# A change to a kernel

A Trainium2 kernel in Tile for eight cores. Each change is traced through the code before it is run; then its result is given, and at the end why.

## The inputs

From the reference program:

~~~python
kernel_name = 'mk_adj_resnorm_d4_adj_64_a9a1d7'
~~~

The reference program's inputs, by name, type and shape, before any split over the cores:

~~~text
x: bfloat16 [8, 2048, 64]
adj: bfloat16 [2048, 2048]
L0_gnn_embedding: bfloat16 [2048, 16]
L0_gnn_weight: bfloat16 [16, 3, 64, 64]
L0_gnn_bias: bfloat16 [16, 64]
L1_gnn_net_params: bfloat16 [8192]
L2_gnn_weight_self: bfloat16 [64, 64]
L2_gnn_weight_neighbor: bfloat16 [64, 64]
L2_gnn_bias: bfloat16 [64]
L3_gnn_weight: bfloat16 [320, 64]
L3_gnn_bias: bfloat16 [64]
~~~

## The kernel

This version passes the check below.

~~~python
import concourse.bass as bass
import concourse.tile as tile
from concourse import mybir
BF = mybir.dt.bfloat16
F32 = mybir.dt.float32
ALU = mybir.AluOpType
ACT = mybir.ActivationFunctionType
BL = (4, 4, 4, 2, 1, 1)
ET = mybir.EngineType
EPS = 1e-5
def input_shard_spec():
    return {"x": (("core_a", "core_b", "hbm"), None, None)}
def kernel(tc, ins, outs):
    nc = tc.nc
    x, adj = ins["x"], ins["adj"]
    emb, w0, b0 = ins["L0_gnn_embedding"], ins["L0_gnn_weight"], ins["L0_gnn_bias"]
    w1 = ins["L1_gnn_net_params"]
    w2s, w2n, b2 = ins["L2_gnn_weight_self"], ins["L2_gnn_weight_neighbor"], ins["L2_gnn_bias"]
    w3, b3 = ins["L3_gnn_weight"], ins["L3_gnn_bias"]
    out = outs[0]
    def bc(ap, axis, n):
        shape = list(ap.shape)
        shape.insert(axis, n)
        return ap.unsqueeze(axis).to_broadcast(shape)
    with tc.tile_pool(name="const", bufs=1) as cp, \
         tc.tile_pool(name="data", bufs=1) as dp, \
         tc.tile_pool(name="work", bufs=3) as wp, \
         tc.tile_pool(name="small", bufs=4) as sp, \
         tc.tile_pool(name="psum", bufs=1, space=bass.MemoryType.PSUM) as pp:
        def mm(o, lhsT, rhs, start):
            nc.tensor.matmul(o, lhsT, rhs, start=start, stop=True, skip_group_check=True)
        def v64(ps):
            return ps.rearrange("p (t f) -> p t f", f=64)
        def big(name):
            return pp.tile([128, 512], F32, tag="big", bufs=5, name=name)
        def wk(name, dt=F32, n=512):
            return pp.tile([128, n], dt, tag="wk", bufs=3, name=name)
        xc = cp.tile([128, 16, 2, 64], BF, name="xc")
        ec = cp.tile([128, 16, 128], BF, name="ec")
        nc.sync.dma_start(ec[:, :, 0:16], emb.rearrange("(t p) d -> p t d", p=128))
        nc.sync.dma_start(xc[:, :, 0, :], x[0].rearrange("(t p) f -> p t f", p=128))
        W = cp.tile([128, 8, 3, 64], BF, name="W")
        Rx = cp.tile([128, 64], BF, name="Rx")
        Re = cp.tile([128, 64], BF, name="Re")
        bt = cp.tile([16, 64], BF, name="bt")
        AT = cp.tile([128, 16, 2048], BF, name="AT")
        xT2 = cp.tile([128, 2048], BF, name="xT2")
        eT = cp.tile([128, 2048], BF, name="eT")
        w0v = w0.rearrange("(j h) k i o -> h k i j o", h=2)
        def loadW(k):
            for h in range(2):
                nc.sync.dma_start(W[h * 64:(h + 1) * 64, :, k, :], w0v[h][k])
        def loadA(k):
            r = slice(b0s[k] * 128, (b0s[k] + BL[k]) * 128)
            nc.sync.dma_start_transpose(AT[:, :, r], adj[r, :])
        b0s = [sum(BL[:k]) for k in range(len(BL))]
        warm = cp.tile([128, 128], BF, name="warm")
        nc.vector.memset(warm[:], 0.0)
        nc.vector.memset(ec[:, 0:8, 16:128], 0.0)
        nc.gpsimd.memset(ec[:, 8:16, 16:128], 0.0)
        loadW(0)
        loadW(2)
        nc.sync.dma_start(bt[:], b0[:, :])
        loadA(0)
        loadW(1)
        for k in range(1, len(BL)):
            loadA(k)
        BD = cp.tile([128, 7, 128], BF, name="BD")
        raw = cp.tile([128, 7, 64], BF, name="raw")
        w1v = w1.rearrange("(l f g) -> f l g", l=2, f=64)
        w3v = w3.rearrange("(k i) o -> i k o", k=5)
        braw = cp.tile([128, 2, 64], BF, name="braw")
        ident = cp.tile([128, 128], BF, name="ident")
        nc.vector.memset(ident[:], 0.0)
        Sel = cp.tile([128, 8, 2, 64], BF, name="Sel")
        nc.vector.memset(Sel[:], 0.0)
        eps = cp.tile([128, 1], F32, name="eps")
        nc.vector.memset(eps[:], EPS)
        wsq = cp.tile([128, 1], F32, name="wsq")
        nc.scalar.activation(wsq[:], eps[:], ACT.Sqrt)
        nc.gpsimd.affine_select(out=ident[:], in_=ident[:], compare_op=ALU.not_equal, fill=1.0,
                                base=0, pattern=[[-1, 128]], channel_multiplier=1)
        nc.gpsimd.affine_select(out=Sel[:], in_=Sel[:], compare_op=ALU.not_equal, fill=1.0, base=0,
                                pattern=[[-2, 8], [-1, 2], [0, 64]], channel_multiplier=1)
        nc.vector.memset(BD[:], 0.0)
        for h in range(2):
            s = slice(h * 64, (h + 1) * 64)
            nc.sync.dma_start(BD[s, 0:2, s], w1v)
            nc.sync.dma_start(raw[s, 0, :], w2n[:, :])
            nc.sync.dma_start(raw[s, 1, :], w2s[:, :])
            nc.sync.dma_start(raw[s, 2:7, :], w3v)
        nc.sync.dma_start(braw[0:1, 0, :], b2[None, :])
        nc.sync.dma_start(braw[0:1, 1, :], b3[None, :])
        def centre(eng, dst, src, S, axis, n):
            eng.scalar_tensor_tensor(dst, bc(S, axis, 64), -1.0 / 64, src, ALU.mult, ALU.add)
        Wx = cp.tile([128, 8, 64], BF, name="Wx")
        Wm = cp.tile([128, 8, 64], BF, name="Wm")
        Wa = cp.tile([128, 8, 64], BF, name="Wa")
        Wd = wp.tile([128, 8, 64], F32, tag="Wd", bufs=1, name="Wd")
        Sw = cp.tile([128, 3, 8], F32, name="Sw")
        Sb = cp.tile([128, 1], F32, name="Sb")
        AX = mybir.AxisListType.X
        def prepR():
            nc.vector.memset(Rx[:], 0.0)
            nc.vector.memset(Re[:], 0.0)
            nc.vector.tensor_scalar(Rx[0:64, :], ident[0:64, 0:64], -1.0 / 64, None, ALU.add)
            nc.vector.tensor_reduce(Sb[0:16, :], bt[:], AX, ALU.add)
            nc.vector.scalar_tensor_tensor(Re[0:16, :], Sb[0:16, :].to_broadcast([16, 64]), -1.0 / 64,
                                           bt[:], ALU.mult, ALU.add)
        def prepWx():
            nc.vector.tensor_tensor(Wd[:], W[:, :, 0, :], W[:, :, 2, :], ALU.subtract)
            nc.vector.tensor_reduce(Sw[:, 0, :], Wd[:], AX, ALU.add)
            centre(nc.vector, Wx[:], Wd[:], Sw[:, 0, :], 2, 8)
        def prepW(k, dst):
            nc.vector.tensor_reduce(Sw[:, k, :], W[:, :, k, :], AX, ALU.add)
            centre(nc.vector, dst[:], W[:, :, k, :], Sw[:, k, :], 2, 8)
        pre = cp.tile([128, 5, 64], F32, name="pre")
        Sp = cp.tile([128, 5], F32, name="Sp")
        Sr = cp.tile([128, 2], F32, name="Sr")
        brow = cp.tile([128, 2, 4, 64], BF, name="brow")
        ones = cp.tile([128, 128], BF, name="ones")
        def prepRest():
            eng = nc.gpsimd
            for h in range(2):
                s = slice(h * 64, (h + 1) * 64)
                eng.tensor_copy(pre[s, 0, :], raw[s, 0, :])
                eng.tensor_tensor(pre[s, 1, :], raw[s, 1, :], ident[s, s], ALU.add)
                eng.tensor_tensor(pre[s, 3, :], raw[s, 3, :], raw[s, 5, :], ALU.add)
                eng.tensor_tensor(pre[s, 4, :], raw[s, 4, :], raw[s, 6, :], ALU.add)
                eng.tensor_tensor(pre[s, 2, :], raw[s, 2, :], pre[s, 4, :], ALU.subtract)
                eng.tensor_tensor(pre[s, 2, :], pre[s, 2, :], ident[s, s], ALU.add)
                eng.tensor_tensor(pre[s, 4, :], pre[s, 4, :], pre[s, 4, :], ALU.add)
            eng.memset(brow[:], 0.0)
            eng.memset(ones[:], 0.0)
            eng.memset(ones[0:1, :], 1.0)
            nc.vector.tensor_reduce(Sp[:], pre[:], AX, ALU.add)
            nc.vector.tensor_reduce(Sr[0:1, :], braw[0:1], AX, ALU.add)
            for h in range(2):
                s = slice(h * 64, (h + 1) * 64)
                centre(nc.vector, BD[s, 2:7, s], pre[s], Sp[s], 2, 5)
            for k in range(2):
                nc.vector.scalar_tensor_tensor(brow[0:1, k], bc(Sr[0:1, k:k + 1].to_broadcast([1, 64]), 1, 4),
                                               -1.0 / 64, bc(braw[0:1, k], 1, 4), ALU.mult, ALU.add)
        E = cp.tile([128, 8, 2048], BF, name="E")
        Ax = dp.tile([128, 16, 2, 64], BF, name="Ax")
        x1 = dp.tile([128, 16, 64], BF, name="x1")
        x2 = dp.tile([128, 16, 64], BF, name="x2")
        x3 = dp.tile([128, 16, 128], BF, name="x3")
        z = dp.tile([128, 16, 64], BF, name="z")
        u = [dp.tile([128, 16, 64], BF, name="u%d" % i) for i in range(4)]
        r3 = z
        xo = dp.tile([128, 4, 256], BF, name="xo")
        xT_2 = dp.tile([128, 16, 128], BF, name="xT_2")
        xT_3 = dp.tile([128, 2048], BF, name="xT_3")
        nc.gpsimd.memset(x3[:, :, 64:128], 0.0)
        ev = E[:, 0:4, :].rearrange("p a b -> p (a b)").rearrange("p (r q) -> p r q", r=8)
        def flat(ap):
            return ap.rearrange("p a b -> p (a b)")
        def ln_stats(ps):
            ss = sp.tile([128, 4], F32, tag="ss", name="ss")
            rs = sp.tile([128, 4], F32, tag="rs", name="rs")
            for t in range(4):
                jk = sp.tile([128, 64], BF, tag="jk", name="jk")
                nc.scalar.activation(jk[:], ps[:, t, :], ACT.Square, scale=0.125,
                                     accum_out=ss[:, t:t + 1])
            return ss, rs
        def ln_apply(ps, dst, st):
            ss, rs = st
            nc.scalar.activation(ss[:], ss[:], ACT.Sqrt, bias=eps[:])
            nc.vector.reciprocal(rs[:], ss[:])
            nc.vector.tensor_tensor(dst, ps, bc(rs[:], 2, 64), ALU.mult)
        def ln_full(y, dst):
            st = sp.tile([128, 4, 6], F32, tag="st", name="st")
            ag = sp.tile([128, 4, 2], F32, tag="ag", name="ag")
            rs = sp.tile([128, 4], F32, tag="rs", name="rs")
            for t in range(4):
                nc.vector.bn_stats(st[:, t, :], y[:, t, :])
            for t in range(4):
                nc.vector.bn_aggr(ag[:, t, :], st[:, t, :])
            nc.scalar.activation(rs[:], ag[:, :, 1], ACT.Sqrt, bias=eps[:])
            nc.vector.reciprocal(rs[:], rs[:])
            nm = sp.tile([128, 4], F32, tag="nm", name="nm")
            nc.vector.scalar_tensor_tensor(nm[:], ag[:, :, 0], -1.0, rs[:], ALU.mult, ALU.mult)
            for t in (0, 1):
                nc.scalar.activation(dst[:, t, :], y[:, t, :], ACT.Identity,
                                     scale=rs[:, t:t + 1], bias=nm[:, t:t + 1])
            nc.gpsimd.tensor_scalar(dst[:, 2, :], y[:, 2, :], ag[:, 2, 0:1], rs[:, 2:3],
                                    ALU.subtract, ALU.mult)
            nc.vector.tensor_scalar(dst[:, 3, :], y[:, 3, :], ag[:, 3, 0:1], rs[:, 3:4],
                                    ALU.subtract, ALU.mult)
        def trblock(src, b, dstT):
            dv = wp.tile([128, 2, 128], BF, tag="xTb", name="xTb") if dstT is None else dstT[:, 2 * b:2 * b + 2, :]
            pt = wk("pt", BF, 256)
            for pr in range(2):
                t = b * 4 + pr * 2
                nc.tensor.transpose(pt[:, pr * 128:(pr + 1) * 128], flat(src[:, t:t + 2, :]), ident[:])
            nc.scalar.copy(dv[:, :, :], pt[:].rearrange("p (a q) -> p a q", q=128))
            return dv
        def projblock(dv, w, udst, b):
            pu = wk("pu")
            for pr in range(2):
                mm(pu[:, pr * 128:(pr + 1) * 128], dv[:, pr, :], BD[:, w, :], pr == 0)
            nc.scalar.copy(udst[:, b * 4:(b + 1) * 4, :], v64(pu[:, 0:256]))
        def dupT(src, n, name):
            pt = wk("pd")
            for t in range(n):
                mm(pt[:, t * 128:(t + 1) * 128], flat(src(t)), ident[:], t == 0)
            o = wp.tile([128, 512], BF, tag="dT", bufs=4, name=name)
            nc.scalar.copy(o[:, 0:n * 128], pt[:, 0:n * 128])
            return o[:, 0:n * 128]
        def newY():
            return wp.tile([128, 8, 512], BF, tag="Y", bufs=4, name="Y")
        def ymul(Y, src, T0, n, cuts=((0, 2, 1), (2, 8, 0))):
            s = slice(T0 * 128, (T0 + n) * 128)
            q = slice((T0 % 4) * 128, (T0 % 4 + n) * 128)
            for (lo, hi, pool) in cuts:
                eng = nc.gpsimd if pool else nc.vector
                eng.tensor_tensor(Y[:, lo:hi, q], E[:, lo:hi, s], bc(src, 1, hi - lo), ALU.mult)
        out0 = []
        def o0g(g):
            return out0[g % 2][:, (g // 2) * 256:(g // 2 + 1) * 256]
        def o0(T):
            return o0g(T // 4)[:, (T % 4) * 64:(T % 4 + 1) * 64]
        def ymm(Y, T0, n, wt):
            for T in range(T0, T0 + n):
                for j in range(8):
                    mm(o0(T), Y[:, j, (T % 4) * 128:(T % 4 + 1) * 128], wt[:, j, :], False)
        def xmm(Y, T):
            st = T in (0, 4)
            if st:
                out0.append(big("out0"))
            mm(o0(T), xT2[:, T * 128:(T + 1) * 128], Rx[:], st)
            mm(o0(T), eT[:, T * 128:(T + 1) * 128], Re[:], False)
            ymm(Y, T, 1, Wx)
        def tr4(src, g, dst):
            pa = wk("pa", BF, 512)
            for t in range(4):
                nc.tensor.transpose(pa[:, t * 128:(t + 1) * 128], src(g * 4 + t), ident[:])
            nc.vector.tensor_copy(dst[:, g * 512:(g + 1) * 512], pa[:])
        def etr(g):
            tr4(lambda t: ec[:, t, :], g, eT)
        def xtr(g):
            tr4(lambda t: flat(xc[:, t]), g, xT2)
        def egroup(g, fill):
            gs = slice(g * 512, (g + 1) * 512)
            xs = xT2[:, gs]
            Y = newY()
            for j in range(8):
                pb = big("pe") if j % 4 == 3 else wk("pe")
                mm(pb[:], flat(Sel[:, j]), eT[:, gs], True)
                if j == 0:
                    if g < 2:
                        etr(2 + g)
                    xtr(g)
                if j == 5 or (j == 2 and g % 2):
                    nc.vector.tensor_copy(E[:, j, gs], pb[:])
                else:
                    nc.scalar.copy(E[:, j, gs], pb[:])
                if j == 1:
                    ymul(Y, xs, g * 4, 4, ((0, 1, 1), (1, 2, 1)))
                if j in (3, 5, 7):
                    lo, hi = {3: (2, 4), 5: (4, 6), 7: (6, 8)}[j]
                    ymul(Y, xs, g * 4, 4, ((lo, hi, 0),))
                if j % 2 == 1 and fill:
                    fill.pop(0)()
            return Y
        def hop1(k):
            ph = wk("hop1")
            n = BL[k]
            for t in range(n):
                T = b0s[k] + t
                for m in range(16):
                    mm(ph[:, t * 64:(t + 1) * 64], AT[:, m, T * 128:(T + 1) * 128], xc[:, m, 0, :],
                       t == 0 and m == 0)
            nc.scalar.copy(Ax[:, b0s[k]:b0s[k] + n], bc(v64(ph[:, 0:n * 64]), 2, 2))
        def dup1(k, Y, cuts=((0, 2, 1), (2, 8, 0))):
            d = dupT(lambda t: Ax[:, b0s[k] + t], BL[k], "AxT")
            ymul(Y, d, b0s[k], BL[k], cuts)
        hop2 = []
        def h2(T, ms):
            hb = T // 8
            st = len(hop2) <= hb
            if st:
                hop2.append(big("hop2"))
            for m in ms:
                mm(hop2[hb][:, (T % 8) * 64:(T % 8 + 1) * 64], AT[:, m, T * 128:(T + 1) * 128],
                   Ax[:, m, 0, :], st)
                st = False
        def hop2old(k):
            for T in range(b0s[k], b0s[k] + BL[k] if k else 0):
                h2(T, range(b0s[k]))
        def hop2new(k):
            for T in range(b0s[k] + BL[k]):
                h2(T, range(b0s[k], b0s[k] + BL[k]))
        def AAxT(g):
            AAx = wp.tile([128, 4, 2, 64], BF, tag="AAx", bufs=4, name="AAx")
            hv = v64(hop2[g // 2][:, (g % 2) * 256:(g % 2 + 1) * 256])
            nc.scalar.activation(AAx[:], bc(hv, 2, 2), ACT.Copy, scale=2.0)
            return AAx
        man = tc.manual_schedule(engines={ET.PE, ET.DVE, ET.Activation, ET.Pool})
        man.__enter__()
        pw = wk("warm")
        for i in range(30):
            mm(pw[:, 0:128], warm[:], warm[:], i == 0)
        etr(0)
        etr(1)
        nc.vector.tensor_copy(xc[:, :, 1, :], xc[:, :, 0, :])
        Yx = [egroup(0, [])]
        prepR()
        prepWx()
        def fills(g):
            return [lambda T=T: xmm(Yx[g], T) for T in range(g * 4, g * 4 + 4)]
        Yx.append(egroup(1, fills(0)))
        Yx.append(egroup(2, fills(1)))
        Yx.append(egroup(3, fills(2)))
        Y1 = []
        def block(k, mid, np=None):
            hop1(k)
            hop2old(k)
            for fn in mid:
                fn()
            if k < 4:
                Y1.append(newY())
            if k < 3:
                dup1(k, Y1[k])
            else:
                dup1(k, Y1[3], ((0, 8, 0),))
            hop2new(k)
        f3 = fills(3)
        block(0, f3[0:2])
        f3[2]()
        f3[3]()
        prepW(1, Wm)
        ymm(Y1[0], 0, 4, Wm)
        block(1, [])
        prepW(2, Wa)
        ymm(Y1[1], 4, 4, Wm)
        block(2, [])
        ymm(Y1[2], 8, 2, Wm)
        block(3, [])
        ymm(Y1[2], 10, 2, Wm)
        block(4, [])
        ymm(Y1[3], 12, 2, Wm)
        block(5, [])
        ORDER = [(0, 0), (0, 1), (0, 2), (0, 3), (1, 0), (1, 1), (1, 2), (2, 0), (3, 0),
                 (1, 3), (2, 1), (3, 1), (2, 2), (3, 2), (2, 3), (3, 3)]
        events = {}
        clock = [0]
        def at(i, fn):
            events.setdefault(i, []).append(fn)
        def run_events():
            for fn in events.pop(clock[0], []):
                fn()
        def hop(src, pre, post, perm=False):
            acc = [None] * 4
            cnt = [0] * 4
            def half(nb):
                return acc[nb][:, 0:256]
            for (mb, nb) in ORDER:
                run_events()
                st = False
                if acc[nb] is None:
                    acc[nb] = big("acc")
                    st = True
                if mb == 0 and pre is not None:
                    pre(nb, half(nb), st)
                    st = False
                for nt in range(4):
                    T = nb * 4 + nt
                    if perm:
                        cols = bass.ds(nb * 512 + nt, 128, step=4)
                    else:
                        cols = slice(T * 128, (T + 1) * 128)
                    for mt in range(4):
                        m = mb * 4 + mt
                        mm(half(nb)[:, nt * 64:(nt + 1) * 64], AT[:, m, cols], src[:, m, :], st)
                        st = False
                cnt[nb] += 1
                if cnt[nb] == 4:
                    post(nb, half(nb))
                clock[0] += 1
        def later(i, src, b, dstT, w, udst, gap=1):
            box = []
            at(i, lambda: box.append(trblock(src, b, dstT)))
            at(i + gap, lambda: projblock(box[0], w, udst, b))
        Y2, dT2 = [], []
        def d2(aa):
            dT2.append(dupT(lambda t: aa[:, t], 4, "AAT"))
        def y2(g, cuts=((0, 2, 1), (2, 8, 0))):
            Y2.append(newY())
            ymul(Y2[g], dT2[g], g * 4, 4, cuts)
        def lnx(g, st):
            ln_apply(v64(o0g(g)), x1[:, g * 4:(g + 1) * 4, :], st)
        def stats(g):
            return ln_stats(v64(o0g(g)))
        one = ((0, 1, 1), (1, 8, 0))
        a0 = AAxT(0)
        d2(a0)
        a1 = AAxT(1)
        a2 = AAxT(2)
        d2(a1)
        a3 = AAxT(3)
        ymm(Y1[3], 14, 2, Wm)
        d2(a2)
        d2(a3)
        y2(0)
        y2(1)
        y2(2, one)
        ymm(Y2[0], 0, 4, Wa)
        st0 = stats(0)
        lnx(0, st0)
        y2(3, one)
        ymm(Y2[1], 4, 4, Wa)
        st1 = stats(1)
        lnx(1, st1)
        b0v = trblock(x1, 0, None)
        ymm(Y2[2], 8, 4, Wa)
        projblock(b0v, 0, u[0], 0)
        st2 = stats(2)
        lnx(2, st2)
        b1v = trblock(x1, 1, None)
        def blk3():
            ymm(Y2[3], 12, 4, Wa)
            lnx(3, stats(3))
        at(0, lambda: projblock(b1v, 0, u[0], 1))
        at(1, blk3)
        later(3, x1, 2, None, 0, u[0])
        later(6, x1, 3, None, 0, u[0])
        prepRest()
        def post1a(nb, ps):
            nc.scalar.activation(z[:, nb * 4:(nb + 1) * 4, :], v64(ps), ACT.Relu)
            later(clock[0] + 3, z, nb, None, 1, u[1])
        hop(u[0], None, post1a)
        def post1b(nb, ps):
            y = wp.tile([128, 4, 64], F32, tag="y", name="y")
            nc.vector.scalar_tensor_tensor(y[:], v64(ps), 0.0, x1[:, nb * 4:(nb + 1) * 4, :],
                                           ALU.max, ALU.add)
            ln_full(y, x2[:, nb * 4:(nb + 1) * 4, :])
            later(clock[0] + 6, x2, nb, xT_2, 2, u[2])
        hop(u[1], None, post1b)
        def pre2(nb, ps, st):
            mm(ps, ones[:], flat(brow[:, 0]), st)
        def post2(nb, ps):
            for pr in range(2):
                mm(ps[:, pr * 128:(pr + 1) * 128], xT_2[:, 2 * nb + pr, :], BD[:, 3, :], False)
            st = ln_stats(v64(ps))
            ln_apply(v64(ps), x3[:, nb * 4:(nb + 1) * 4, 0:64], st)
            def tr3():
                pt = wk("pt", BF, 512)
                for t in range(4):
                    nc.tensor.transpose(pt[:, t * 128:(t + 1) * 128], x3[:, nb * 4 + t, :], ident[:])
                nc.vector.tensor_copy(xT_3[:, nb * 512:(nb + 1) * 512], pt[:])
            def pj3():
                pu = wk("pu")
                for t in range(4):
                    mm(pu[:, t * 64:(t + 1) * 64], xT_3[:, nb * 512 + t * 128:nb * 512 + (t + 1) * 128],
                       BD[:, 6, 0:64], t == 0)
                nc.scalar.copy(u[3][:, nb * 4:(nb + 1) * 4, :], v64(pu[:, 0:256]))
            at(clock[0] + 5, tr3)
            at(clock[0] + 6, pj3)
        hop(u[2], pre2, post2)
        def post3a(nb, ps):
            for t in range(4):
                mm(ps[:, t * 64:(t + 1) * 64], xT_3[:, nb * 512 + t * 128:nb * 512 + (t + 1) * 128],
                   BD[:, 5, 0:64], False)
            nc.scalar.copy(r3[:, nb * 4:(nb + 1) * 4, :], v64(ps))
        hop(u[3], None, post3a)
        def pre3(nb, ps, st):
            mm(ps, ones[:], flat(brow[:, 1]), st)
            for t in range(4):
                mm(ps[:, t * 64:(t + 1) * 64], xT_3[:, bass.ds(nb * 512 + t, 128, step=4)], BD[:, 4, 0:64], False)
        def post3b(nb, ps):
            st = ln_stats(v64(ps))
            ln_apply(v64(ps), v64(xo[:, nb, :]), st)
        hop(r3, pre3, post3b, perm=True)
        man.__exit__(None, None, None)
        with tc.collective(replica_groups=[list(range(8))], shared_outs=[ev], sems=4) as cc:
            for b in range(4):
                s = slice(b * 256, (b + 1) * 256)
                cc.remote_dma_broadcast_einops(ev[:, :, s], xo[:, b, :],
                                               remote_sem=cc.sems[b], repeat="R p f -> S p R f")
            for b in range(4):
                s = slice(b * 256, (b + 1) * 256)
                cc.wait_inc(cc.sems[b], 16, acquire=[ev[:, :, s]])
                o = out[:, b * 512:(b + 1) * 512, :].rearrange("r (p j) f -> p r (j f)", j=4)
                nc.sync.dma_start(o, ev[:, :, s])
~~~

## The check

Each version is built for the chip and then run in the instruction-level simulator with its race detector on. The run must end, and the outputs must be finite and agree with the reference within bounds. A version can fail by a data race, a semaphore race, a deadlock, NaN or inf, wrong values, a read of memory that it has not written, or a refusal by the build. The simulator fills memory that was never written with NaN and refuses most reads of bytes that still belong to an earlier tile. Tile gives a tile its slot at its first write; tiles of one tag take their slots in the order in which the code first writes them, while other ready work may be reordered; a deadlock over slots is found when the kernel is built. The race detector takes semaphore waits and drains, with what follows from them, as order. Queue order serves between TensorE's matmuls and transposes, except in the row-tile case below; on another engine it does not order a compute instruction's write after an earlier compute instruction's read, whatever the distance. It also counts as data races, when nothing orders them, two engines on one PSUM bank and 32-partition quadrant, reads included; two matmuls from different row tiles of one tiling mode into one bank and quadrant; and two Pool instructions in which different Q7 cores both read or both write the same 16 partitions, the cores being counted from each operand's start partition. A wait on an engine's compute instruction covers its earlier compute instructions. Most reads of SBUF or PSUM bytes last written under another tensor's name are refused, padding included.

## Change 1, to the kernel above

~~~diff
--- before.py
+++ after.py
@@ -56,6 +56,8 @@
         b0s = [sum(BL[:k]) for k in range(len(BL))]
         warm = cp.tile([128, 128], BF, name="warm")
         nc.vector.memset(warm[:], 0.0)
+        nc.vector.memset(Rx[:], 0.0)
+        nc.vector.memset(Re[:], 0.0)
         nc.vector.memset(ec[:, 0:8, 16:128], 0.0)
         nc.gpsimd.memset(ec[:, 8:16, 16:128], 0.0)
         loadW(0)
@@ -101,8 +103,6 @@
         Sb = cp.tile([128, 1], F32, name="Sb")
         AX = mybir.AxisListType.X
         def prepR():
-            nc.vector.memset(Rx[:], 0.0)
-            nc.vector.memset(Re[:], 0.0)
             nc.vector.tensor_scalar(Rx[0:64, :], ident[0:64, 0:64], -1.0 / 64, None, ALU.add)
             nc.vector.tensor_reduce(Sb[0:16, :], bt[:], AX, ALU.add)
             nc.vector.scalar_tensor_tensor(Re[0:16, :], Sb[0:16, :].to_broadcast([16, 64]), -1.0 / 64,
@@ -150,8 +150,8 @@
         u = [dp.tile([128, 16, 64], BF, name="u%d" % i) for i in range(4)]
         r3 = z
         xo = dp.tile([128, 4, 256], BF, name="xo")
-        xT_2 = dp.tile([128, 16, 128], BF, name="xT_2")
-        xT_3 = dp.tile([128, 2048], BF, name="xT_3")
+        xT_2 = E[:, 4, :].rearrange("p (a b) -> p a b", b=128)
+        xT_3 = E[:, 5, :]
         nc.gpsimd.memset(x3[:, :, 64:128], 0.0)
         ev = E[:, 0:4, :].rearrange("p a b -> p (a b)").rearrange("p (r q) -> p r q", r=8)
         def flat(ap):
@@ -209,7 +209,7 @@
             nc.scalar.copy(o[:, 0:n * 128], pt[:, 0:n * 128])
             return o[:, 0:n * 128]
         def newY():
-            return wp.tile([128, 8, 512], BF, tag="Y", bufs=4, name="Y")
+            return wp.tile([128, 8, 512], BF, tag="Y", bufs=5, name="Y")
         def ymul(Y, src, T0, n, cuts=((0, 2, 1), (2, 8, 0))):
             s = slice(T0 * 128, (T0 + n) * 128)
             q = slice((T0 % 4) * 128, (T0 % 4 + n) * 128)
@@ -241,38 +241,37 @@
             tr4(lambda t: ec[:, t, :], g, eT)
         def xtr(g):
             tr4(lambda t: flat(xc[:, t]), g, xT2)
-        def egroup(g, fill):
+        def egroup(g, fill, dv):
             gs = slice(g * 512, (g + 1) * 512)
             xs = xT2[:, gs]
             Y = newY()
             for j in range(8):
                 pb = big("pe") if j % 4 == 3 else wk("pe")
                 mm(pb[:], flat(Sel[:, j]), eT[:, gs], True)
-                if j == 0:
-                    if g < 2:
-                        etr(2 + g)
-                    xtr(g)
-                if j == 5 or (j == 2 and g % 2):
+                if j in dv:
                     nc.vector.tensor_copy(E[:, j, gs], pb[:])
                 else:
                     nc.scalar.copy(E[:, j, gs], pb[:])
+                for fn in fill.get(j, []):
+                    fn()
                 if j == 1:
                     ymul(Y, xs, g * 4, 4, ((0, 1, 1), (1, 2, 1)))
                 if j in (3, 5, 7):
-                    lo, hi = {3: (2, 4), 5: (4, 6), 7: (6, 8)}[j]
-                    ymul(Y, xs, g * 4, 4, ((lo, hi, 0),))
-                if j % 2 == 1 and fill:
-                    fill.pop(0)()
+                    ymul(Y, xs, g * 4, 4, ((j - 1, j + 1, 0),))
             return Y
+        def hop1t(k, t, ph):
+            T = b0s[k] + t
+            for m in range(16):
+                mm(ph[:, t * 64:(t + 1) * 64], AT[:, m, T * 128:(T + 1) * 128], xc[:, m, 0, :],
+                   t == 0 and m == 0)
+        def hop1e(k, ph):
+            n = BL[k]
+            nc.scalar.copy(Ax[:, b0s[k]:b0s[k] + n], bc(v64(ph[:, 0:n * 64]), 2, 2))
         def hop1(k):
             ph = wk("hop1")
-            n = BL[k]
-            for t in range(n):
-                T = b0s[k] + t
-                for m in range(16):
-                    mm(ph[:, t * 64:(t + 1) * 64], AT[:, m, T * 128:(T + 1) * 128], xc[:, m, 0, :],
-                       t == 0 and m == 0)
-            nc.scalar.copy(Ax[:, b0s[k]:b0s[k] + n], bc(v64(ph[:, 0:n * 64]), 2, 2))
+            for t in range(BL[k]):
+                hop1t(k, t, ph)
+            hop1e(k, ph)
         def dup1(k, Y, cuts=((0, 2, 1), (2, 8, 0))):
             d = dupT(lambda t: Ax[:, b0s[k] + t], BL[k], "AxT")
             ymul(Y, d, b0s[k], BL[k], cuts)
@@ -292,10 +291,13 @@
         def hop2new(k):
             for T in range(b0s[k] + BL[k]):
                 h2(T, range(b0s[k], b0s[k] + BL[k]))
-        def AAxT(g):
+        def AAxT(g, dve=False):
             AAx = wp.tile([128, 4, 2, 64], BF, tag="AAx", bufs=4, name="AAx")
-            hv = v64(hop2[g // 2][:, (g % 2) * 256:(g % 2 + 1) * 256])
-            nc.scalar.activation(AAx[:], bc(hv, 2, 2), ACT.Copy, scale=2.0)
+            hv = bc(v64(hop2[g // 2][:, (g % 2) * 256:(g % 2 + 1) * 256]), 2, 2)
+            if dve:
+                nc.vector.tensor_scalar(AAx[:], hv, 2.0, None, ALU.mult)
+            else:
+                nc.scalar.activation(AAx[:], hv, ACT.Copy, scale=2.0)
             return AAx
         man = tc.manual_schedule(engines={ET.PE, ET.DVE, ET.Activation, ET.Pool})
         man.__enter__()
@@ -305,43 +307,48 @@
         etr(0)
         etr(1)
         nc.vector.tensor_copy(xc[:, :, 1, :], xc[:, :, 0, :])
-        Yx = [egroup(0, [])]
-        prepR()
-        prepWx()
-        def fills(g):
-            return [lambda T=T: xmm(Yx[g], T) for T in range(g * 4, g * 4 + 4)]
-        Yx.append(egroup(1, fills(0)))
-        Yx.append(egroup(2, fills(1)))
-        Yx.append(egroup(3, fills(2)))
-        Y1 = []
-        def block(k, mid, np=None):
+        def xm(T):
+            return lambda: xmm(Yx[T // 4], T)
+        Yx, Y1 = [], []
+        def prep0():
+            prepWx()
+            prepR()
+        Yx.append(egroup(0, {0: [lambda: etr(2), lambda: xtr(0), lambda: xtr(1)], 1: [prep0]}, ()))
+        Yx.append(egroup(1, {0: [lambda: etr(3)], 3: [lambda: xtr(2)], 5: [xm(0)], 7: [xm(1)]}, (2, 5)))
+        h0 = []
+        def h1first():
+            h0.append(big("hop1"))
+            hop1t(0, 0, h0[0])
+        Yx.append(egroup(2, {1: [lambda: xtr(3), xm(2)], 3: [xm(3)], 5: [h1first],
+                             7: [lambda: hop1t(0, 1, h0[0])]}, (2, 5)))
+        Yx.append(egroup(3, {1: [lambda: hop1t(0, 2, h0[0])],
+                             3: [lambda: hop1t(0, 3, h0[0]), lambda: hop1e(0, h0[0])],
+                             5: [xm(4)], 7: [xm(5)]}, (2, 5)))
+        def newY1(k):
+            if k < 4:
+                Y1.append(newY())
+            dup1(k, Y1[min(k, 3)], ((0, 2, 1), (2, 8, 0)) if k < 3 else ((0, 8, 0),))
+        newY1(0)
+        xm(6)()
+        xm(7)()
+        prepW(1, Wm)
+        hop2new(0)
+        xm(8)()
+        hop1(1)
+        hop2old(1)
+        for T in (9, 10, 11):
+            xm(T)()
+        newY1(1)
+        hop2new(1)
+        prepW(2, Wa)
+        ymm(Y1[0], 0, 4, Wm)
+        for T in range(12, 16):
+            xm(T)()
+        for k in range(2, 6):
             hop1(k)
             hop2old(k)
-            for fn in mid:
-                fn()
-            if k < 4:
-                Y1.append(newY())
-            if k < 3:
-                dup1(k, Y1[k])
-            else:
-                dup1(k, Y1[3], ((0, 8, 0),))
+            newY1(k)
             hop2new(k)
-        f3 = fills(3)
-        block(0, f3[0:2])
-        f3[2]()
-        f3[3]()
-        prepW(1, Wm)
-        ymm(Y1[0], 0, 4, Wm)
-        block(1, [])
-        prepW(2, Wa)
-        ymm(Y1[1], 4, 4, Wm)
-        block(2, [])
-        ymm(Y1[2], 8, 2, Wm)
-        block(3, [])
-        ymm(Y1[2], 10, 2, Wm)
-        block(4, [])
-        ymm(Y1[3], 12, 2, Wm)
-        block(5, [])
         ORDER = [(0, 0), (0, 1), (0, 2), (0, 3), (1, 0), (1, 1), (1, 2), (2, 0), (3, 0),
                  (1, 3), (2, 1), (3, 1), (2, 2), (3, 2), (2, 3), (3, 3)]
         events = {}
@@ -395,37 +402,43 @@
             return ln_stats(v64(o0g(g)))
         one = ((0, 1, 1), (1, 8, 0))
         a0 = AAxT(0)
+        a1 = AAxT(1, True)
+        ymm(Y1[1], 4, 2, Wm)
         d2(a0)
-        a1 = AAxT(1)
+        ymm(Y1[1], 6, 2, Wm)
+        d2(a1)
         a2 = AAxT(2)
-        d2(a1)
+        y2(0)
+        ymm(Y1[2], 8, 2, Wm)
+        d2(a2)
         a3 = AAxT(3)
-        ymm(Y1[3], 14, 2, Wm)
-        d2(a2)
+        y2(1)
+        ymm(Y1[2], 10, 2, Wm)
         d2(a3)
-        y2(0)
-        y2(1)
-        y2(2, one)
+        ymm(Y1[3], 12, 4, Wm)
         ymm(Y2[0], 0, 4, Wa)
         st0 = stats(0)
+        y2(2, ((0, 1, 1), (1, 4, 0)))
         lnx(0, st0)
-        y2(3, one)
+        ymul(Y2[2], dT2[2], 8, 4, ((4, 8, 0),))
         ymm(Y2[1], 4, 4, Wa)
+        b0v = trblock(x1, 0, None)
         st1 = stats(1)
+        y2(3, ((0, 1, 1), (1, 4, 0)))
+        projblock(b0v, 0, u[0], 0)
         lnx(1, st1)
-        b0v = trblock(x1, 0, None)
+        ymul(Y2[3], dT2[3], 12, 4, ((4, 8, 0),))
         ymm(Y2[2], 8, 4, Wa)
-        projblock(b0v, 0, u[0], 0)
+        b1v = trblock(x1, 1, None)
         st2 = stats(2)
+        projblock(b1v, 0, u[0], 1)
         lnx(2, st2)
-        b1v = trblock(x1, 1, None)
         def blk3():
             ymm(Y2[3], 12, 4, Wa)
             lnx(3, stats(3))
-        at(0, lambda: projblock(b1v, 0, u[0], 1))
-        at(1, blk3)
-        later(3, x1, 2, None, 0, u[0])
-        later(6, x1, 3, None, 0, u[0])
+        at(3, blk3)
+        later(5, x1, 2, None, 0, u[0])
+        later(7, x1, 3, None, 0, u[0], 2)
         prepRest()
         def post1a(nb, ps):
             nc.scalar.activation(z[:, nb * 4:(nb + 1) * 4, :], v64(ps), ACT.Relu)
~~~

### Trace

1. The hunks, in order.
- The memsets of `Rx` and `Re` move from `prepR` to the start.
- `xT_2` and `xT_3` stop being `dp` tiles and become views of `E` rows 4 and 5.
- Tag `Y` goes from 4 to 5 slots.
- `egroup` takes a fill dictionary and a set `dv` of DVE copies; etr/xtr become fills.
- `hop1` splits into `hop1t` and `hop1e`; block 0's hop1 uses a `big` PSUM tile.
- `AAxT` gains a DVE form.
- The block sequence is rewritten, and the `Wm` products move later.
- The second-hop sequence is reordered; `blk3` and the two `later` calls for u[0] get new clocks (3, 5, 7), the last one with gap 2.

2. Space. Removed: xT_2 is 16*128*2 = 4096 B and xT_3 is 2048*2 = 4096 B. Added: one Y slot is 8*512*2 = 8192 B. The change is zero, so the SBUF total is that of the passing code. PSUM stays at 5 + 3 = 8 banks.

3. Memsets of Rx/Re. Both tiles are created before the new lines, and DVE writes them ahead of `tensor_scalar(Rx[0:64...` and of the Re write. `prep0` needs `ident`, `bt` and `W`, all written above in code order. First use is `xm(0)` in group 1, after `prep0` in group 0. This closes.

4. Are the views of `E` safe? The last reads of E rows 4 and 5 are the `ymul(Y2[3], dT2[3], 12, 4, ((4, 8, 0),))` multiplies. The first write of xT_2 is the `trblock` event scheduled by `post1b`, in the second hop or after it. It follows in code, and Tile records the write-after-read on E. `ev` covers rows 0 to 3 only, so the broadcast does not touch rows 4 and 5. Reads and writes share the name E. The shapes fit: 2048 = 16*128. This closes.

5. Transposes as fills. Group 0 needs eT group 0 (etr(0) is before) and xT2 group 0 at j=1 (`xtr(0)` at j=0). Group 1 needs xtr(1), in group 0. Group 2 needs etr(2) from group 0 and xtr(2) from group 1 at j=3. Group 3 needs etr(3) from group 1 and xtr(3) from group 2 at j=1. Every `pb` is copied out before the fills run, so `wk` does not pile up.

6. `big` slots, in first-write order: pe, pe (g0); pe, out0[0], pe (g1); pe, hop1, pe (g2); pe, out0[1], pe (g3); hop2[0]; hop2[1]; then the accs. Could five run out? hop1 is freed by `hop1e` at j=3 of group 3. The long-lived tiles at once are out0[0], hop1 and later out0[1], with the pe tiles copied at once. After the groups, out0[0], out0[1], hop2[0] and hop2[1] make four. In the first hop, out0[0] is freed after `lnx(2, st2)` and both hop2 tiles after the AAxT copies. acc 0 to 2 take three slots beside out0[1]; at clock 3 one slot is left for acc 3, and `blk3` runs first anyway. No cycle.

7. Y slots. The tiles are Yx0 to Yx3, Y1[0..3], Y2[0..3]. Y1[1] needs Yx0 freed: xm(0) to xm(3) are done in groups 1 and 2. Y1[2] needs Yx1: xm(7) is before `prepW(1, Wm)`. Y1[3] needs Yx2: xm(11) comes earlier. Y2[0] needs Y1[0] or Yx3 freed: `ymm(Y1[0], 0, 4, Wm)` and xm(15) both come earlier. Y2[1] can take the other of these two slots: `ymm(Y1[0], 0, 4, Wm)` and xm(15) are before the k loop. Y2[2] needs Y1[1], and its two ymm calls precede. Y2[3] needs Y1[2], whose ymm 8 and 10 precede. All readers are earlier in code, so this closes.

8. Accumulation. xm(0) starts out0[0] and xm(4) starts out0[1]; xm(8) and xm(12) use `start` False on columns 256 up, where the bits are clear. As the Trainium skill's PSUM page states, a matmul without `first_mm` overwrites where the bit is clear. Each Wm product follows the xm of its T. For hop2: new(0) gives T 0-3 over m 0-3; old(1) gives T 4-7 over m 0-3; new(1) gives T 0-7 over m 4-7; old(2) opens bank two with T=8. The sums are complete.

9. `AAxT(1, True)`: DVE `tensor_scalar` has a single PSUM input and a bf16 SBUF output, which is legal. ACT and DVE both read bank hop2[0]; the language's bank tracking serializes two engines on one bank of a tensor. This closes.

10. The first hop's clocks. `run_events()` runs at the start of each ORDER entry, and `clock[0] += 1` at its end, beginning at 0. ORDER by index: 0-3 are (0,0..3); 4 (1,0); 5 (1,1); 6 (1,2); 7 (2,0); 8 (3,0); 9 (1,3). When must each block of u[0] exist?
- Block 0: `projblock(b0v, 0, u[0], 0)` before the hop, read from index 0. Good.
- Block 1: `projblock(b1v, 0, u[0], 1)` before the hop, read at index 4. Good.
- Block 2: `later(5, x1, 2, None, 0, u[0])` does trblock at 5 and projblock at 6; read at index 7. Good.
- Block 3: `later(7, x1, 3, None, 0, u[0], 2)`. The signature is `later(i, src, b, dstT, w, udst, gap=1)`, so gap is 2. trblock is at 7 and projblock at 7 + 2 = 9. Index 8 is (3, 0): m = 12 to 15, and `mm(..., AT[:, m, cols], src[:, m, :], st)` reads `u[0][:, 12:16, :]`.

11. Does anything else write u[0] block 3 before index 8? `u` tiles come from `dp` with bufs=1, under no memset. The only writers are the `projblock` copies, `nc.scalar.copy(udst[:, b * 4:(b + 1) * 4, :], ...)`, with b = 3 for this block alone, emitted at clock 9. The removed call was `later(6, x1, 3, ...)` with gap 1: projection at 7, before index 8. So the dependency was satisfied then and is lost now.

12. Could scheduling save it? Tile takes dependencies from code order: the sixteen matmuls of index 8 are recorded with no writer before them, and the later copy becomes a write-after-read. TensorE is also under `manual_schedule`, so the order stands. The read meets bytes no instruction has written. Since write follows read with an ordering, it is not primarily a race. If the read were let through, NaN would enter acc[0], through post1a into z and onward.

13. Ranking. The slot, space, PSUM and alias steps close. The one fault is certain on every schedule: at index 8 of the first hop, TensorE reads `u[0][:, 12:16, :]`, which is first written at clock 9. The forecast is a refused read of never-written memory, with NaN as the less likely form of the same fault.

Verdict before the run: it reads memory that it has not written, or goes out of bounds (chance of passing: 3 in 100).

### Result

The version read memory that it had not written, or went out of bounds.

~~~text
concourse.bass_interp.WorkerFailure: Worker process crashed during simulation: 1 (exit code 1), 2 (exit code 1), 3 (exit code 1), 4 (exit code 1), 5 (exit code 1), 6 (exit code 1), 7 (exit code 1), 8 (exit code 1)
Worker 1 raised RuntimeError: Attempt to read data for sbuf tensor u0_184 (id: 40) accessed memory that's uninitialized
(The other workers' errors are in this exception's `raised`, and on stderr.)
~~~

## Trying a fix

Steps 10 and 11 found it: `u0_184` is `u[0]`, whose block 3 is first written at clock 9 by `later(7, x1, 3, None, 0, u[0], 2)`, one entry after index 8, (3, 0), reads it. The projection must be emitted by clock 8.

~~~diff
--- before.py
+++ after.py
@@ -439,5 +439,5 @@
         at(3, blk3)
         later(5, x1, 2, None, 0, u[0])
-        later(7, x1, 3, None, 0, u[0], 2)
+        later(7, x1, 3, None, 0, u[0])
         prepRest()
         def post1a(nb, ps):
~~~

The default gap of 1 puts the projection at clock 8, and `run_events()` runs it before the matmuls of index 8. The transpose stays at 7, after `blk3` at 3 has written block 3 of `x1`. No tile or byte is added, and the `wk` tile is copied out at once. What remains is a fault that the first one hid, such as in the `E` views or the reordered products, but their orders recount as complete. Chance of passing: 88 in 100.

The patched version passed the check.

The run confirms that block 3 projected at clock 8, ahead of the matmuls of that entry, closes the refused read, and the check reports no second fault behind it; the patched version was not run on a chip. The patch cures the fault. It gives up the second clock between transpose and projection. Starting the pair at 6 with gap 2 would also meet the deadline, but no run tested that.

## Why change 1 failed

The rule is code order: a reader placed before its writer gets no dependency on it. Before the change, block 3 was projected at 6 + 1 = 7, ahead of its first reader at index 8. The spare entry is not needed, since `run_events()` comes before the matmuls of its entry, but 7 + 2 = 9 comes after them. The refusal of unwritten memory is the checker's. On a chip (not run) the same order would feed leftover SBUF bytes into `acc[0]`, so the results would be wrong.

The trace in hindsight. Steps 10 and 11 decided it and hold. Step 12 leans on `manual_schedule` keeping the traced order, which the printed code does not define, but the result agrees. The result settles that the read is refused rather than carried on as NaN. The patched version keeps the `E` views, the five `Y` slots and the DVE `AAxT`, so the closings of steps 4, 7 and 9 stand in the simulator.

To carry over. When a producer's clock or gap changes in an event-driven hop, compute start plus gap and compare it with the index at which the order list first reads that block. Here the sum may equal that index, because the events of an entry run before its matmuls, but it may not exceed it.
